# A change to a kernel

A Trainium2 kernel in Tile for eight cores. Each change is traced through the code before it is run; then its result is given, and at the end why.

## The inputs

From the reference program:

~~~python
kernel_name = 'mk_early_fusion_d1_tok_img768_r4_259458'
~~~

The reference program's inputs, by name, type and shape, before any split over the cores:

~~~text
x: bfloat16 [8, 3, 224, 224]
txt: bfloat16 [8, 128, 192]
L0_tok_w: bfloat16 [192, 768]
L0_tok_b: bfloat16 [192]
L0_tok_cls_token: bfloat16 [1, 1, 192]
L0_tok_pos_embedding: bfloat16 [1, 730, 192]
L0_attn_W1: bfloat16 [192, 384]
L0_attn_b1: bfloat16 [384]
L0_attn_W2: bfloat16 [192, 384]
L0_attn_b2: bfloat16 [384]
L0_attn_conv_w: bfloat16 [384, 1, 4]
L0_attn_conv_b: bfloat16 [384]
L0_attn_Wf: bfloat16 [384, 192]
L0_attn_bf: bfloat16 [192]
L0_attn_A: bfloat16 [384, 16]
L0_attn_WB: bfloat16 [384, 16]
L0_attn_bB: bfloat16 [16]
L0_attn_WC: bfloat16 [384, 16]
L0_attn_bC: bfloat16 [16]
L0_attn_WD: bfloat16 [384, 384]
L0_attn_bD: bfloat16 [384]
L0_attn_Dvec: bfloat16 [384]
L0_ffn_phi: bfloat16 [192, 64, 1]
L0_ffn_scale: bfloat16 [1]
L0_ffn_w1: bfloat16 [64, 192, 768]
L0_ffn_b1: bfloat16 [64, 768]
L0_ffn_w2: bfloat16 [64, 768, 192]
L0_ffn_b2: bfloat16 [64, 192]
~~~

## The kernel

This version passes the check below.

~~~python
import concourse.bass as bass
import concourse.tile as tile
from concourse import mybir
from concourse.libnrt import PhysicalAddress, get_dma_mask_from_physical, logical_to_physical_core_id
BF = mybir.dt.bfloat16
F32 = mybir.dt.float32
ACTF = mybir.ActivationFunctionType
OP = mybir.AluOpType
AX = mybir.AxisListType
ET = mybir.EngineType
RG = [list(range(8))]
ALL8 = ("core_a", "core_b", "hbm")
T = 858
D = 192
H = 384
NE = 64
EL = 8
FH = 768
TP = 896
TA = 512
ROWS = (128, 128, 128, 128, 128, 128, 90)
def input_shard_spec():
    return {
        "x": (ALL8, None, None, None),
        "txt": (ALL8, None, None),
        "L0_ffn_w1": (ALL8, None, None),
        "L0_ffn_b1": (ALL8, None),
        "L0_ffn_w2": (ALL8, None, None),
        "L0_ffn_b2": (ALL8, None),
    }
def to_pa(arm, rank):
    logical = arm.logical - arm.logical % 8 + rank
    return PhysicalAddress.from_phys(logical_to_physical_core_id(logical, arm.node_id_4), node_id=arm.node_id_4)
def kernel(tc, ins, outs):
    nc = tc.nc
    with (
        tc.sbuf_pool(name="c", bufs=1) as cp,
        tc.sbuf_pool(name="w", bufs=6) as wp,
        tc.psum_pool(name="ps", bufs=1) as pp,
        nc.allow_low_precision(reason="bf16 activations"),
        tc.manual_schedule(engines={ET.PE, ET.DVE, ET.Activation, ET.Pool, ET.SP}),
    ):
        body(tc, nc, ins, outs[0], cp, wp, pp)
def tok(ap, j):
    if j < 4:
        return ap[:, j:TA:4]
    if j < 6:
        return ap[:, TA + j - 4 : 768 : 2]
    return ap[:, 768:T]
def body(tc, nc, ins, out, cp, wp, pp):
    V, S, G, PE = nc.vector, nc.scalar, nc.gpsimd, nc.tensor
    PSB = {"t": 3, "s": 3, "x": 2}
    ones = cp.tile([128, 128], BF, name="ones")
    V.memset(ones[:], 1.0)
    def ps(tag, dt=F32, fill=0):
        t = pp.tile([128, 512], F32, name="ps_" + tag, tag=tag, bufs=PSB[tag])
        for _ in range(fill):
            PE.matmul(t[:, 0:128], lhsT=ones[:], rhs=ones[:], start=True, stop=True)
        return t[:].bitcast(BF) if dt == BF else t[:]
    def row(ap):
        return ap.rearrange("(o d) -> o d", o=1)
    x_sb = cp.tile([84, 8, 224], BF, name="x_sb")
    tw = cp.tile([96, 2, 768], BF, name="tw")
    P = cp.tile([128, 7, D], BF, name="P")
    clsr = cp.tile([1, 2, D], BF, name="clsr")
    tokb = cp.tile([128, D], BF, name="tokb")
    cwb = cp.tile([128, H, 4], BF, name="cwb")
    cols = cp.tile([128, 3, 3], BF, name="cols")
    cw4 = cp.tile([128, 3, 4], BF, name="cw4")
    W1a = cp.tile([128, H], BF, name="W1a")
    W1b = cp.tile([128, H], BF, name="W1b")
    W2a = cp.tile([128, H], BF, name="W2a")
    W2b = cp.tile([128, H], BF, name="W2b")
    WfX = cp.tile([128, 3, 256], BF, name="WfX")
    bfb = cp.tile([128, D], BF, name="bfb")
    bfc = cp.tile([128, 2], BF, name="bfc")
    phA = cp.tile([128, NE], BF, name="phA")
    phB = cp.tile([64, NE], BF, name="phB")
    scl = cp.tile([128, 1], BF, name="scl")
    w1e = cp.tile([97, EL, 2, FH], BF, name="w1e")
    w2e = cp.tile([128, EL, 6 * D], BF, name="w2e")
    b2r = cp.tile([1, EL, D], BF, name="b2r")
    pos = ins["L0_tok_pos_embedding"]
    txt = ins["txt"]
    col = lambda n: ins[n].rearrange("(k p) -> p k", p=128)
    phi = ins["L0_ffn_phi"].rearrange("d n o -> d (n o)")
    W1, W2, bf = ins["L0_attn_W1"], ins["L0_attn_W2"], ins["L0_attn_bf"]
    nc.sync.dma_start(out=x_sb[:], in_=ins["x"][0].rearrange("c (y i) w -> (c y) i w", i=8))
    nc.scalar.dma_start(out=tw[:], in_=ins["L0_tok_w"].rearrange("(k p) f -> p k f", p=96))
    tiny = cp.tile([1, 8], F32, name="tiny")
    V.memset(tiny[:], 1.0)
    S.sqrt(tiny[:, 6:7], tiny[:, 7:8])
    ident = cp.tile([128, 128], BF, name="ident")
    G.memset(ident[:], 0.0)
    G.affine_select(
        out=ident[:], in_=ident[:], compare_op=OP.not_equal, fill=1.0, base=0,
        pattern=[[-1, 128]], channel_multiplier=1,
    )
    V.memset(P[:, 4:7, :], 0.0)
    nc.sync.dma_start(out=P[:, 0:4, :], in_=pos[0, 0:512, :].rearrange("(p a) d -> p a d", a=4))
    nc.sync.dma_start(out=phA[:], in_=phi[0:128])
    nc.sync.dma_start(out=cwb[:], in_=ins["L0_attn_conv_w"].rearrange("(u c) o k -> u (c o) k", u=1).broadcast_to([128, H, 4]))
    nc.sync.dma_start(out=P[0:96, 4:6, :], in_=pos[0, 512:704, :].rearrange("(p a) d -> p a d", a=2))
    nc.sync.dma_start(out=P[96:109, 4:6, :], in_=pos[0, 704:730, :].rearrange("(p a) d -> p a d", a=2))
    nc.sync.dma_start(out=WfX[:, :, 0:D], in_=ins["L0_attn_Wf"].rearrange("(k p) f -> p k f", p=128))
    nc.sync.dma_start(out=W1a[:], in_=W1[0:128])
    nc.sync.dma_start(out=W1b[0:64], in_=W1[128:192])
    nc.sync.dma_start(out=W1b[64:128], in_=W1[128:192])
    nc.sync.dma_start(out=W2a[:], in_=W2[0:128])
    nc.sync.dma_start(out=W2b[0:64], in_=W2[128:192])
    nc.sync.dma_start(out=W2b[64:128], in_=W2[128:192])
    for i, n in enumerate(("L0_attn_conv_b", "L0_attn_b1", "L0_attn_b2")):
        nc.sync.dma_start(out=cols[:, i, :], in_=col(n))
    nc.sync.dma_start(out=cw4[:], in_=ins["L0_attn_conv_w"].rearrange("(m p) o k -> p m (o k)", p=128))
    nc.sync.dma_start(out=bfb[:], in_=row(bf).broadcast_to([128, D]))
    nc.gpsimd.dma_start(out=tokb[:], in_=row(ins["L0_tok_b"]).broadcast_to([128, D]))
    nc.gpsimd.dma_start(out=phB[:], in_=phi[128:192])
    nc.gpsimd.dma_start(out=clsr[:, 0, :], in_=ins["L0_tok_cls_token"][0])
    nc.gpsimd.dma_start(out=clsr[:, 1, :], in_=pos[0, 0:1, :])
    nc.gpsimd.dma_start(out=P[0:90, 6, :], in_=txt[0, 38:128, :])
    nc.gpsimd.dma_start(out=P[109:112, 4:6, :], in_=txt[0, 0:6, :].rearrange("(p a) d -> p a d", a=2))
    nc.gpsimd.dma_start(out=P[112:128, 4:6, :], in_=txt[0, 6:38, :].rearrange("(p a) d -> p a d", a=2))
    nc.gpsimd.dma_start(out=scl[:], in_=row(ins["L0_ffn_scale"]).broadcast_to([128, 1]))
    nc.sync.dma_start(out=bfc[:, 0:1], in_=bf[0:128].rearrange("(p o) -> p o", o=1))
    nc.sync.dma_start(out=bfc[0:64, 1:2], in_=bf[128:192].rearrange("(p o) -> p o", o=1))
    for q in range(2):
        es = slice(q * 4, q * 4 + 4)
        nc.sync.dma_start(
            out=w1e[0:96, es].rearrange("p e k f -> p (e k) f"),
            in_=ins["L0_ffn_w1"][es].rearrange("e (k p) f -> p (e k) f", p=96),
        )
        nc.sync.dma_start(
            out=w2e[:, es], in_=ins["L0_ffn_w2"][es].rearrange("e (p c) d -> p e (c d)", p=128)
        )
        if q == 0:
            nc.sync.dma_start(out=w1e[96:97, :, 1, :], in_=ins["L0_ffn_b1"].rearrange("(o e) f -> o e f", o=1))
            nc.sync.dma_start(out=b2r[:], in_=ins["L0_ffn_b2"].rearrange("(o e) d -> o e d", o=1))
    mhalf = cp.tile([128, 7], F32, name="mhalf")
    V.memset(mhalf[:], -0.5)
    xA = cp.tile([128, 3 + T], BF, name="xA")
    xB = cp.tile([128, 3 + T], BF, name="xB")
    V.memset(xA[:, 0:3], 0.0)
    V.memset(xB[:, 0:3], 0.0)
    agT = cp.tile([128, 3, TP], BF, name="agT")
    V.memset(agT[:, :, T:], 0.0)
    xr = cp.tile([97, 2, 32, EL], BF, name="xr")
    V.memset(xr[:], 0.0)
    V.memset(xr[96:97, 1, :, :], 1.0)
    h1b = cp.tile([128, 7, 256], BF, name="h1b")
    V.memset(h1b[:, 6, D:], 0.0)
    PT = cp.tile([128, 3, 1 + 28 * 27], BF, name="PT")
    V.memset(PT[:, :, 0:1], 0.0)
    xb = cp.tile([84, 28, 64], BF, name="xb")
    for lo, hi, eng in ((0, 10, V.tensor_copy), (18, 28, S.copy), (10, 18, V.tensor_copy)):
        eng(
            out=xb[:, lo:hi, :].bitcast(F32).rearrange("p b (i j) -> p b i j", i=8),
            in_=x_sb[:].bitcast(F32)[:, :, lo * 4 : hi * 4].rearrange("p i (b j) -> p b i j", j=4),
        )
    twb = cp.tile([96, 2, 6, 128], BF, name="twb")
    for k in range(2):
        (V.tensor_copy, S.copy)[k](
            out=twb[:, k].bitcast(F32).rearrange("p q (x i j) -> p q i x j", x=2, i=8),
            in_=tw[:, k].bitcast(F32).rearrange("p (q i x j) -> p q i x j", q=6, i=8, x=2),
        )
    sqA = cp.tile([128, NE], BF, name="sqA")
    sqB = cp.tile([64, NE], BF, name="sqB")
    G.tensor_tensor(out=sqA[:], in0=phA[:], in1=phA[:], op=OP.mult)
    G.tensor_tensor(out=sqB[:], in0=phB[:], in1=phB[:], op=OP.mult)
    crow = cp.tile([1, D], F32, name="crow")
    G.tensor_tensor(out=crow[:], in0=clsr[:, 0, :], in1=clsr[:, 1, :], op=OP.add)
    W1cA = cp.tile([128, 4, H], BF, name="W1cA")
    W1cB = cp.tile([128, 2, H], BF, name="W1cB")
    cwv = cwb[:].rearrange("p c k -> p k c")
    cwT = cp.tile([128, 4, 128], BF, name="cwT")
    PTv = PT[:, :, 1:].rearrange("p c (y b) -> p c y b", y=28)
    twT = cp.tile([128, 6, D], BF, name="twT")
    def tw_tr(h, eng):
        pt = ps("t", BF)
        for q in range(3):
            for k in range(2):
                PE.transpose(
                    pt[:, q * D + k * 96 : q * D + k * 96 + 96], twb[:, k, h * 3 + q, :], ident[0:96, 0:96]
                )
        eng(out=twT[:, h * 3 : h * 3 + 3, :], in_=pt[:, 0 : 3 * D].rearrange("p (q d) -> p q d", q=3))
    for g, (lo, hi, tag, eng) in enumerate(
        ((0, 9, "s", V.tensor_copy), (9, 18, "s", S.copy), (18, 23, "s", V.tensor_copy), (23, 27, "x", S.copy))
    ):
        pt = ps(tag, BF, fill=25 if g == 0 else 0)
        for bx in range(lo, hi):
            q = bx - lo
            PE.transpose(
                pt[:, q * 84 : q * 84 + 84], xb[:, bx : bx + 2, :].rearrange("p b f -> p (b f)"), ident[0:84, 0:84]
            )
        eng(
            out=PTv[:, :, :, lo:hi],
            in_=pt[:, 0 : (hi - lo) * 84].rearrange("p (b c y) -> p c y b", b=hi - lo, c=3),
        )
    tw_tr(0, V.tensor_copy)
    tw_tr(1, S.copy)
    h1 = cp.tile([128, 7, D], BF, name="h1")
    st = cp.tile([128, 7, 6], F32, name="st")
    mv = cp.tile([128, 7, 2], F32, name="mv")
    rs = cp.tile([128, 7], F32, name="rs")
    sd = cp.tile([128, 7], F32, name="sd")
    xn = cp.tile([128, 7, D], BF, name="xn")
    hp = {}
    def s1_mm(j, fill=0):
        pt = ps("s" if j == 3 else "t", fill=fill)[:, 0:D]
        m = (128, 128, 128, 128, 109, 109, 0)[j]
        base, step = (j, 4) if j < 4 else (TA + j - 4, 2)
        if m < 128:
            PE.matmul(pt, lhsT=ident[:], rhs=P[:, j, :], start=True, stop=(j == 6))
        for c in range(3 if m else 0):
            for dy in range(2):
                s0 = base + dy * 27
                PE.matmul(
                    pt[0:m], lhsT=PT[:, c, s0 : s0 + step * (m - 1) + 1 : step], rhs=twT[:, c * 2 + dy, :],
                    start=(m == 128 and c == 0 and dy == 0), stop=(m < 128 and c == 2 and dy == 1),
                )
        if m == 128:
            PE.matmul(pt, lhsT=ident[:], rhs=P[:, j, :], start=False, stop=True)
        hp[j] = pt
    def s1_st(*js):
        for j in js:
            if j < 4:
                V.bn_stats(st[:, j, :], hp[j])
                S.copy(out=h1[:, j, :], in_=hp[j])
            else:
                V.bn_stats(st[:, j, :], h1[:, j, :])
        for j in js:
            V.bn_aggr(mv[:, j, :], st[:, j, :])
    def s1_rs(lo, hi):
        V.tensor_scalar(out=rs[:, lo:hi], in0=mv[:, lo:hi, 1], scalar1=1e-5, scalar2=None, op0=OP.add)
        G.tensor_tensor(out=rs[:, lo:hi], in0=rs[:, lo:hi], in1=mhalf[:, lo:hi], op=OP.pow)
    def s1_rs_sqrt(lo, hi, meanwhile):
        V.tensor_scalar(out=rs[:, lo:hi], in0=mv[:, lo:hi, 1], scalar1=1e-5, scalar2=None, op0=OP.add)
        S.sqrt(rs[:, lo:hi], rs[:, lo:hi])
        if meanwhile:
            meanwhile()
        V.reciprocal(rs[:, lo:hi], rs[:, lo:hi])
    def s1_hb(b):
        n = 2 if b < 3 else 1
        sl = slice(2 * b, 2 * b + n)
        G.tensor_tensor(
            out=h1b[:, sl, 0:D], in0=h1[:, sl, :], in1=bfb[:].unsqueeze(1).broadcast_to([128, n, D]), op=OP.add
        )
    def s1_norm(j):
        V.tensor_scalar(
            out=xn[:, j, :], in0=h1[:, j, :], scalar1=mv[:, j, 0:1],
            scalar2=rs[:, j : j + 1], op0=OP.subtract, op1=OP.mult,
        )
    def s1_tr(lo, hi, fill=0):
        pa, pb = ps("x", BF, fill), ps("s", BF)
        for j in range(lo, hi):
            c = slice((j - lo) * 128, (j - lo + 1) * 128)
            PE.transpose(pa[:, c], xn[:, j, 0:128], ident[:])
        for j in range(lo, hi):
            c = slice((j - lo) * 128, (j - lo + 1) * 128)
            PE.transpose(pb[0:64, c], xn[:, j, 128:192], ident[:])
        pc = pb[0:64]
        if lo == 0:
            pc = ps("s")[64:128]
            for j in range(4):
                PE.matmul(
                    pc[:, j * 128 : (j + 1) * 128], lhsT=xn[:, j, 128:192], rhs=ident[:], start=(j == 0), stop=(j == 3),
                    tile_position=(0, 64),
                )
        for l, h in ((lo, hi),) if lo == 0 else ((4, 6), (6, 7)):
            t0, n = ((0, 512), None, (512, 256), (768, 90))[l // 2]
            a = h - l
            s0 = (l - lo) * 128
            f = lambda ap: ap[:, s0 : s0 + n].rearrange("p (a q) -> p a q", a=a)
            w = lambda ap, c: ap[:, c + t0 : c + t0 + n].rearrange("p (q a) -> p a q", a=a)
            V.tensor_copy(out=w(xA, 3), in_=f(pa))
            (V.tensor_copy if lo else S.copy)(out=w(xB[0:64], 3), in_=f(pb[0:64]))
            V.tensor_copy(out=w(xB[64:128], 2), in_=f(pc))
    cbt = cp.tile([128, 3], F32, name="cbt")
    b2c = cp.tile([128, 3], F32, name="b2c")
    nb1 = cp.tile([128, 3], F32, name="nb1")
    cw3 = cp.tile([128, 3, 3], F32, name="cw3")
    cv = cp.tile([128, 3, 3], BF, name="cv")
    def conv_w(eng, h0, h1):
        n, hs_ = h1 - h0, slice(h0, h1)
        cw = cwv[:, :, hs_] if eng is G else cwT[:]
        b = lambda w, k: w[:, hs_].unsqueeze(1).broadcast_to([w.shape[0], k, n])
        eng.tensor_tensor(out=W1cA[:, :, hs_], in0=cw, in1=b(W1a[:], 4), op=OP.mult)
        for lo in (0, 64):
            eng.tensor_tensor(
                out=W1cB[lo : lo + 64, :, hs_], in0=cw[lo : lo + 64, lo // 64 : 4 : 2], in1=b(W1b[lo : lo + 64], 2),
                op=OP.mult,
            )
    def conv_bias():
        G.tensor_scalar(out=nb1[:], in0=cols[:, 1, :], scalar1=-1.0, scalar2=None, op0=OP.mult)
        G.tensor_copy(out=cw3[:, 2, :], in_=cw4[:, :, 0])
        G.tensor_tensor(out=cw3[:, 1, :], in0=cw3[:, 2, :], in1=cw4[:, :, 1], op=OP.add)
        G.tensor_tensor(out=cw3[:, 0, :], in0=cw3[:, 1, :], in1=cw4[:, :, 2], op=OP.add)
        G.tensor_tensor(
            out=cv[:].rearrange("p m t -> p t m"), in0=cw3[:], in1=nb1[:].unsqueeze(1).broadcast_to([128, 3, 3]),
            op=OP.mult,
        )
    def conv_cbt():
        G.tensor_tensor(out=cbt[:], in0=cw3[:, 0, :], in1=cw4[:, :, 3], op=OP.add)
        G.tensor_tensor(out=cbt[:], in0=cbt[:], in1=cols[:, 1, :], op=OP.mult)
        G.tensor_tensor(out=cbt[:], in0=cbt[:], in1=cols[:, 0, :], op=OP.add)
    def conv_cols():
        G.tensor_copy(out=cwc[:], in_=cw4[:])
        G.tensor_copy(out=b2c[:], in_=cols[:, 2, :])
    cwc = cp.tile([128, 3, 4], F32, name="cwc")
    gs, act_in = {}, {}
    def s2_mm(items, c0, c1):
        items = [(w, m, tag, c0 - (back[0] if back else 0)) for w, m, tag, *back in items]
        pt = [ps(it[2]) for it in items]
        for p, (w, m, _, c) in zip(pt, items):
            PE.matmul(
                p[:, 0 : c1 - c], lhsT=w[0][:, m * 128 : m * 128 + 128], rhs=xA[:, 3 + c : 3 + c1], start=True, stop=False
            )
        for i, (p, (w, m, _, c)) in enumerate(zip(pt, items)):
            r, o = slice(64 * i, 64 * i + 64), 3 - i
            PE.matmul(
                p[:, 0 : c1 - c], lhsT=w[1][r, m * 128 : m * 128 + 128], rhs=xB[r, o + c : o + c1],
                start=False, stop=True,
            )
        return pt
    A_W, G_W = (W1a, W1b), (W2a, W2b)
    def s2_gsilu(m, p, c0, c1):
        gs[m] = wp.tile([128, 512], BF, name="g_sb")
        S.activation(gs[m][:, 0 : c1 - c0], p[:, 0 : c1 - c0], ACTF.Silu, bias=b2c[:, m : m + 1])
    def s2_g(ms, c0, c1, tag):
        for m, p in zip(ms, s2_mm([(G_W, m, tag) for m in ms], c0, c1)):
            s2_gsilu(m, p, c0, c1)
    as_ = {}
    def s2_silu(m, c0, c1, src):
        as_[m] = wp.tile([128, 512], BF, name="a_sb")
        S.activation(as_[m][:, 0 : c1 - c0], src, ACTF.Silu, bias=cbt[:, m : m + 1])
    def s2_mul(m, c0, c1, eng=V):
        n = c1 - c0
        eng.tensor_tensor(out=agT[:, m, c0:c1], in0=as_[m][:, 0:n], in1=gs[m][:, 0:n], op=OP.mult)
    def s2_a(m, c0, c1, later=False):
        n = c1 - c0
        ms = slice(m * 128, m * 128 + 128)
        pa = ps("s")
        for tap in range(4):
            PE.matmul(
                pa[:, 0:n], lhsT=W1cA[:, tap, ms], rhs=xA[:, c0 + tap : c1 + tap], start=(tap == 0), stop=False
            )
        if c0 == 0:
            PE.matmul(pa[:, 0:3], lhsT=ident[:], rhs=cv[:, m, :], start=False, stop=False)
        for i in range(2):
            PE.matmul(
                pa[:, 0:n], lhsT=W1cB[:, i, ms], rhs=xB[:, c0 + 2 * i : c1 + 2 * i], start=False, stop=(i == 1)
            )
        s2_silu(m, c0, c1, pa[:, 0:n])
        if not later:
            s2_mul(m, c0, c1)
    up, ca = {}, {}
    def s2_u_act(m, i):
        ca.setdefault(m, []).append(cp.tile([128, TA], BF, name=f"ca{m}{i}"))
        sh = 1 - i
        S.activation(ca[m][i][:, sh:], up[m][:, 0 : TA - sh], ACTF.Copy, scale=cwc[:, m, 2 + i : 3 + i])
    def s2_u_dve(m, i):
        t, tap = ca[m][i], 1 - i
        sh = 3 - tap
        if i == 0:
            V.tensor_copy(out=t[:, 0:1], in_=cv[:, m, 0:1])
        else:
            V.tensor_tensor(out=t[:, 1:3], in0=t[:, 1:3], in1=cv[:, m, 1:3], op=OP.add)
        V.scalar_tensor_tensor(
            out=t[:, sh:], in0=up[m][:, 0 : TA - sh], scalar=cwc[:, m, tap : tap + 1], in1=t[:, sh:],
            op0=OP.mult, op1=OP.add,
        )
        if i == 1:
            a, b = ca[m]
            V.tensor_tensor(out=a[:], in0=a[:], in1=b[:], op=OP.add)
    phcA = cp.tile([128, NE], BF, name="phcA")
    phcB = cp.tile([64, NE], BF, name="phcB")
    rn = cp.tile([128, NE], F32, name="rn")
    pm = cp.tile([128, NE], F32, name="pm")
    pn_ = []
    def phi_prep():
        pn = ps("x")
        pn_.append(pn)
        for i, (o, r) in enumerate(((0, sqA), (NE, phA), (0, sqB), (NE, phB))):
            PE.matmul(pn[:, o : o + NE], lhsT=ones[0 : r.shape[0], 0:128], rhs=r[:], start=(i == 0), stop=(i == 3))
        V.tensor_scalar(out=rn[:], in0=pn[:, 0:NE], scalar1=1e-24, scalar2=None, op0=OP.max)
        S.sqrt(rn[:], rn[:])
    def phi_pm():
        S.activation(pm[:], pn_[0][:, NE : 2 * NE], ACTF.Copy, scale=-1.0 / D)
    def phi_mean():
        for w, p, k in ((phcA, phA, 128), (phcB, phB, 64)):
            G.tensor_tensor(out=w[:], in0=pm[0:k], in1=p[:], op=OP.add)
    def phi_inv(h):
        V.reciprocal(rn[:, h * 32 : h * 32 + 32], rn[:, h * 32 : h * 32 + 32])
    def phi_scale():
        G.tensor_scalar(out=rn[:], in0=rn[:], scalar1=scl[:], scalar2=None, op0=OP.mult)
        for w, k in ((phcA, 128), (phcB, 64)):
            G.tensor_tensor(out=w[:], in0=w[:], in1=rn[0:k], op=OP.mult)
    WfTA = cp.tile([128, H], BF, name="WfTA")
    WfTB = cp.tile([64, H], BF, name="WfTB")
    bfp = cp.tile([128, NE], F32, name="bfp")
    wfp = []
    def wf_tr(k):
        if not wfp:
            pa = ps("x", BF)
            wfp.extend((pa, pa[:, 512:1024]))
        d0, d1 = ((0, 128), (128, 192))[k]
        for m in range(3):
            PE.transpose(wfp[k][0 : d1 - d0, m * 128 : m * 128 + 128], WfX[:, m, d0:d1], ident[:])
    def wf_phi():
        pw = ps("x")
        for k, (w, b, ph) in enumerate(((WfTA, bfc[:, 0:1], phcA), (WfTB, bfc[0:64, 1:2], phcB))):
            for m in range(4):
                l = w[:, m * 128 : m * 128 + 128] if m < 3 else b.broadcast_to([b.shape[0], 128])
                PE.matmul(
                    pw[:, m * NE : m * NE + NE], lhsT=l, rhs=ph[:], start=(k == 0 and m == 0), stop=(k == 1 and m == 3)
                )
        wfp.append(pw)
    def wf_phi_out():
        pw = wfp[2]
        o = pw[:, 3 * NE : 4 * NE]
        V.tensor_copy(out=WfX[:, :, D:], in_=pw[:, 0 : 3 * NE].rearrange("p (m e) -> p m e", m=3))
        V.tensor_copy(out=bfp[:], in_=o)
    def u1(lo, hi):
        pu = ps("x")
        for k, (x, ph) in enumerate(((xA, phcA), (xB[0:64], phcB))):
            js = range(4) if lo == 0 else (4, 6, 5)
            for j in js:
                o = pu[0 : ROWS[j], (j - lo) * NE : (j - lo + 1) * NE]
                PE.matmul(
                    o, lhsT=tok(x[:, 3:], j), rhs=ph[:], start=(k == 0 and j == lo), stop=(k == 1 and j == js[-1])
                )
        for j in range(lo, hi):
            k = ROWS[j]
            V.scalar_tensor_tensor(
                out=h1b[0:k, j, D:], in0=pu[0:k, (j - lo) * NE : (j - lo + 1) * NE], scalar=sd[0:k, j : j + 1],
                in1=bfp[0:k], op0=OP.mult, op1=OP.add,
            )
    h2 = cp.tile([128, 7, D], BF, name="h2")
    st2 = cp.tile([128, 7, 6], F32, name="st2")
    mv2 = cp.tile([128, 7, 2], F32, name="mv2")
    s2t = cp.tile([128, 7], F32, name="s2t")
    q2 = cp.tile([128, 7], F32, name="q2")
    xn2 = cp.tile([128, 7, D + 1], BF, name="xn2")
    G.memset(xn2[:, :, D:], 1.0)
    L = cp.tile([128, 7, NE], BF, name="L")
    h2p = {}
    def s3_mm(j, ms):
        if ms[0] == 0:
            h2p[j] = ps({2: "s", 3: "x"}.get(j, "t"))[:, 0:256]
        pt = h2p[j]
        for m in ms:
            l = tok(agT[:, m], j) if j < 6 else agT[:, m, 768:TP]
            PE.matmul(pt, lhsT=l, rhs=WfX[:, m, :], start=(m == 0), stop=(m == 2 and j >= 4))
        if j < 4:
            s3_h1(j, True)
    def s3_h1(j, stop):
        PE.matmul(h2p[j], lhsT=ident[:], rhs=h1b[:, j, :], start=False, stop=stop)
    def s3_stat(lo, hi):
        js = slice(lo, hi)
        for j in range(lo, hi):
            V.bn_stats(st2[:, j, :], h2p[j][:, 0:D])
            S.copy(out=h2[:, j, :], in_=h2p[j][:, 0:D])
        for j in range(lo, hi):
            V.bn_aggr(mv2[:, j, :], st2[:, j, :])
        V.tensor_scalar(
            out=q2[:, js], in0=mv2[:, js, 1], scalar1=float(D), scalar2=1e-24 * 1e-5, op0=OP.mult, op1=OP.max
        )
        G.tensor_tensor(out=s2t[:, js], in0=q2[:, js], in1=mhalf[:, js], op=OP.pow)
    def s3_L(j, act=False):
        if act:
            S.activation(L[:, j, :], h2p[j][:, D:], ACTF.Copy, scale=s2t[:, j : j + 1])
            return
        V.tensor_scalar(out=L[:, j, :], in0=h2p[j][:, D:], scalar1=s2t[:, j : j + 1], scalar2=None, op0=OP.mult)
    def s3_norm(j, eng=V):
        eng.tensor_scalar(
            out=xn2[:, j, 0:D], in0=h2[:, j, :], scalar1=mv2[:, j, 0:1], scalar2=s2t[:, j : j + 1],
            op0=OP.subtract, op1=OP.mult,
        )
    neg = cp.tile([NE, 512], BF, name="neg")
    nmx = cp.tile([NE, 2], F32, name="nmx")
    nmb = cp.tile([NE, 2], BF, name="nmb")
    ff = cp.tile([NE, 1], F32, name="ff")
    G.memset(L[:, 6, :], 0.0)
    dk = cp.tile([128, 7, NE], BF, name="dk")
    xsE = cp.tile([NE, D + 1], BF, name="xsE")
    GR = ((0, 4), (4, 7))
    LT = {}
    def lt(g, fill=0):
        lo, hi = GR[g]
        pt = LT[g] = ps("x", BF, fill)
        for j in range(lo, hi):
            k = ROWS[j]
            PE.transpose(pt[0:NE, (j - lo) * 128 : (j - lo) * 128 + k], L[0:k, j, :], ident[0:k, 0:k])
    def lt_n(g):
        return sum(ROWS[j] for j in range(*GR[g]))
    def lt_max(g):
        src = LT[g][0:NE, 0 : lt_n(g)]
        if g == 0:
            V.tensor_reduce(out=nmb[:, 0:1], in_=src, axis=AX.X, op=OP.max, negate=True)
        else:
            V.tensor_scalar(
                out=neg[:, 0 : lt_n(g)], in0=src, scalar1=-1.0, scalar2=nmx[:, 0:1], op0=OP.mult, op1=OP.min,
                accum_out=nmb[:, 1:2],
            )
    def lt_nmx(g):
        V.tensor_copy(out=nmx[:, g : g + 1], in_=nmb[:, g : g + 1])
    EL_ = {}
    def e_mm(g):
        lo, hi = GR[g]
        if g not in EL_:
            EL_[g] = ps("s")[:, 0 : (hi - lo) * NE]
            PE.matmul(EL_[g], lhsT=ident[:], rhs=L[:, lo:hi, :].rearrange("p j n -> p (j n)"), start=True, stop=False)
            return
        PE.matmul(
            EL_[g], lhsT=nmb[:, g : g + 1].broadcast_to([NE, 128]),
            rhs=ident[0:NE, 0:NE].unsqueeze(1).broadcast_to([NE, hi - lo, NE]), start=False, stop=True,
        )
    def e_exp(g):
        lo, hi = GR[g]
        S.activation(dk[:, lo:hi, :].rearrange("p j n -> p (j n)"), EL_[g], ACTF.Exp)
    def disp2a(fill=0):
        px = ps("s", fill=fill)
        for j in range(4):
            PE.matmul(px[0:NE, 0 : D + 1], lhsT=dk[:, j, :], rhs=xn2[:, j, :], start=(j == 0), stop=(j == 3))
        return px
    def disp2b(fill=0):
        px = ps("s", fill=fill)
        for i, (j, k) in enumerate(((4, 128), (5, 128), (6, 90), (None, NE))):
            for q in (0, 1):
                l, r = (xn2[0:k, j, :], dk[0:k, j, :]) if i < 3 else (xsE[:], ident[0:NE, 0:NE])
                PE.matmul(
                    px[0:97, q * NE : (q + 1) * NE], lhsT=l[:, q * 96 : q * 96 + 97], rhs=r,
                    start=(i == 0 and q == 0), stop=(i == 3 and q == 1),
                )
        return px
    cm = cp.tile([128, 7], F32, name="cm")
    ce = cp.tile([128, 7, NE], F32, name="ce")
    cs = cp.tile([128, 7], F32, name="cs")
    cn = cp.tile([128, 7, NE], BF, name="cn")
    cT = cp.tile([NE, TP], BF, name="cT")
    def b7(ap, g):
        lo, hi = GR[g]
        return ap[:, lo:hi].unsqueeze(2).broadcast_to([128, hi - lo, NE])
    def comb_max(lo, hi):
        V.reduce_max(cm[:, lo:hi], L[:, lo:hi, :], axis=AX.X)
    def comb_sub(g):
        js = slice(*GR[g])
        G.tensor_tensor(out=ce[:, js, :], in0=L[:, js, :], in1=b7(cm, g), op=OP.subtract)
    def comb_exp(g):
        js = slice(*GR[g])
        S.activation(ce[:, js, :], ce[:, js, :], ACTF.Exp)
    def comb2(g, eng):
        js = slice(*GR[g])
        V.reduce_sum(cs[:, js], ce[:, js, :], axis=AX.X)
        V.reciprocal(cs[:, js], cs[:, js])
        eng.tensor_tensor(out=cn[:, js, :], in0=ce[:, js, :], in1=b7(cs, g), op=OP.mult)
    def comb_tr(g, eng, bank):
        lo, hi = GR[g]
        pt = bank.bitcast(BF)
        for j in range(lo, hi):
            PE.transpose(pt[0:NE, (j - lo) * 128 : (j - lo + 1) * 128], cn[:, j, :], ident[:])
        eng(out=cT[:, lo * 128 : hi * 128], in_=pt[0:NE, 0 : (hi - lo) * 128])
    phi_prep()
    def p_add(a, b, k):
        V.tensor_tensor(
            out=P[0:k, a:b, :], in0=P[0:k, a:b, :], in1=tokb[0:k].unsqueeze(1).broadcast_to([k, b - a, D]), op=OP.add
        )
    p_add(0, 4, 128)
    p_add(4, 6, 109)
    phi_inv(0)
    phi_inv(1)
    phi_pm()
    phi_mean()
    S.copy(out=cwT[:], in_=cwv[:, :, 256:384])
    for j in range(4):
        s1_mm(j)
    S.copy(out=hp[0][0:1], in_=crow[:])
    s1_st(0, 1)
    s1_rs(0, 2)
    phi_scale()
    s1_st(2, 3)
    wf_tr(0)
    wf_tr(1)
    s1_mm(4)
    s1_mm(5)
    s1_mm(6)
    S.copy(out=WfTA[:], in_=wfp[0][:, 0:H])
    s1_rs_sqrt(2, 4, lambda: (s1_norm(0), s1_norm(1)))
    S.activation(tiny[:, 0:1], tiny[:, 1:2], ACTF.Silu)
    for j in range(4, 7):
        S.copy(out=h1[:, j, :], in_=hp[j])
    s1_norm(2)
    s1_norm(3)
    V.tensor_copy(out=WfTB[:], in_=wfp[1][0:64, 0:H])
    conv_cols()
    conv_w(G, 0, 128)
    s1_tr(0, 4)
    wf_phi()
    s1_st(4, 5, 6)
    conv_bias()
    s1_rs(4, 7)
    conv_cbt()
    wf_phi_out()
    conv_w(V, 256, 384)
    up[1], g1 = s2_mm([(A_W, 1, "t"), (G_W, 1, "t")], 0, TA)
    s2_u_act(1, 0)
    s2_u_act(1, 1)
    s2_gsilu(1, g1, 0, TA)
    s2_g((0, 2), 0, TA, "s")
    for j in range(4, 7):
        s1_norm(j)
    s2_a(0, 0, TA, later=True)
    s2_u_dve(1, 0)
    s1_tr(4, 7)
    s2_u_dve(1, 1)
    s1_hb(0)
    s1_hb(1)
    s1_hb(2)
    s1_hb(3)
    s2_mul(0, 0, TA, G)
    ya = cp.tile([NE, D], BF, name="ya")
    ys = cp.tile([8, EL, D], BF, name="ys")
    y = cp.tile([128, 8, D], BF, name="y")
    NB = (1, 2, 2, 2)
    P3 = ((0, 4, 128, 0, 4), (4, 6, 128, TA, 2), (6, 8, 45, 768, 2))
    P4 = ((0, 2, 128, 0, 4), (2, 4, 128, 2, 4)) + P3[1:]
    PIECES = (P3, P4, P3, P3)
    yr = [
        [cp.tile([pc[2], nb, pc[1] - pc[0], D], BF, name=f"yr{g}_{i}") for i, pc in enumerate(PIECES[g])]
        for g, nb in enumerate(NB)
    ]
    yall = [t for g in yr for t in g]
    fl = lambda ap: ap.rearrange("p a d -> p (a d)")
    with tc.collective(replica_groups=RG, shared_outs=[xr[:, :, 0:8, :], ya[:]] + [t[:] for t in yall], sems=15) as cc:
        V.reciprocal(sd[:], rs[:])
        s2_a(2, 0, TA)
        ub, g1 = s2_mm([(A_W, 1, "t", 3), (G_W, 1, "t")], TA, T)
        cb = [cp.tile([128, T - TA], BF, name=f"cb{i}") for i in range(2)]
        for i in range(2):
            S.activation(cb[i][:], ub[:, 2 + i : 2 + i + T - TA], ACTF.Copy, scale=cwc[:, 1, 2 + i : 3 + i])
        s2_silu(1, 0, TA, ca[1][0][:])
        for i in range(2):
            V.scalar_tensor_tensor(
                out=cb[i][:], in0=ub[:, 1 - i : 1 - i + T - TA], scalar=cwc[:, 1, 1 - i : 2 - i], in1=cb[i][:],
                op0=OP.mult, op1=OP.add,
            )
        G.tensor_tensor(out=cb[0][:], in0=cb[0][:], in1=cb[1][:], op=OP.add)
        s2_mul(1, 0, TA)
        s2_gsilu(1, g1, TA, T)
        s2_g((0, 2), TA, T, "s")
        s2_a(0, TA, T, later=True)
        u1(0, 4)
        s2_mul(0, TA, T)
        for j in range(4):
            s3_mm(j, (0, 1, 2))
        s2_silu(1, TA, T, cb[0][:])
        s2_mul(1, TA, T, G)
        s3_stat(0, 2)
        s3_stat(2, 4)
        nb2 = cp.tile([128, 4], F32, name="nb2")
        G.tensor_tensor(out=nb2[:], in0=mv2[:, 0:4, 0], in1=s2t[:, 0:4], op=OP.mult)
        G.tensor_scalar(out=nb2[:], in0=nb2[:], scalar1=-1.0, scalar2=None, op0=OP.mult)
        def s3_norm_act(j):
            S.activation(
                xn2[:, j, 0:D], h2[:, j, :], ACTF.Identity, scale=s2t[:, j : j + 1], bias=nb2[:, j : j + 1]
            )
        s3_L(0, act=True)
        s3_L(1, act=True)
        u1(4, 7)
        s2_a(2, TA, T)
        s3_L(2, act=True)
        s3_L(3, act=True)
        s3_norm(0, G)
        S.activation(tiny[:, 2:3], tiny[:, 3:4], ACTF.Exp)
        for j in range(4, 7):
            s3_mm(j, (0, 1))
        for j in range(4, 7):
            s3_h1(j, False)
        for j in range(4, 7):
            s3_mm(j, (2,))
        s3_norm(1)
        comb_max(0, 2)
        s3_stat(4, 5)
        s3_stat(5, 7)
        s3_norm_act(2)
        s3_norm_act(3)
        lt(0)
        e_mm(0)
        lt_max(0)
        s3_L(4)
        comb_max(2, 4)
        comb_sub(0)
        s3_L(5)
        s3_L(6, act=True)
        ps("s", fill=24)
        e_mm(0)
        e_exp(0)
        comb_exp(0)
        s3_norm(4, G)
        lt_nmx(0)
        s3_norm(5)
        ps("s", fill=3)
        lt(1)
        e_mm(1)
        lt_max(1)
        lt_nmx(1)
        px0 = disp2a()
        e_mm(1)
        ps("s", fill=6)
        S.activation(ff[:], nmx[:, 0:1], ACTF.Exp, bias=nmx[:, 1:2], scale=-1.0)
        e_exp(1)
        s3_norm(6)
        V.tensor_scalar(out=xsE[:], in0=px0[0:NE, 0 : D + 1], scalar1=ff[:], scalar2=None, op0=OP.mult)
        comb_max(4, 7)
        comb_sub(1)
        comb_exp(1)
        S.activation(tiny[:, 4:5], tiny[:, 5:6], ACTF.Gelu)
        xsT = cp.tile([97, 2, NE], BF, name="xsT")
        px = disp2b()
        V.tensor_copy(out=xsT[:], in_=px[0:97, 0 : 2 * NE].rearrange("p (k n) -> p k n", k=2))
        inc = cc.remote_dma_broadcast_einops(
            xr[:, :, 0:8, :], xsT[:], remote_sem=cc.sems[0], rearrange="R p k (S e) -> S p k R e"
        )
        cc.wait_inc(cc.sems[0], inc, acquire=[xr[:, :, 0:8, :]])
        def y_lhs(s):
            if s < 6:
                return ident[:], cT[:, s * 128 : (s + 1) * 128], h2[:, s, :]
            return ident[0:90, s - 6 : 90 : 2], cT[:, 768 + s - 6 : T : 2], h2[0:90, 6, :]
        yp = {}
        def y_pre(b):
            yp[b] = ps("t" if b < 3 else "x")
            for i in range(2):
                l, _, r = y_lhs(2 * b + i)
                PE.matmul(yp[b][0 : l.shape[1], i * D : i * D + D], lhsT=l, rhs=r, start=(i == 0), stop=False)
        hs = cp.tile([128, 2, 6, 128], BF, name="hs")
        hT = cp.tile([128, EL, 6, 8], BF, name="hT")
        rt = cp.tile([128, 2], F32, name="rt")
        def l1_sum():
            pt = ps("x")
            for q in range(2):
                for e4 in range(4):
                    PE.matmul(
                        pt[e4 * 32 : e4 * 32 + 32, q : q + 1], lhsT=xr[:, 1, :, q * 4 + e4], rhs=ident[0:97, 96:97],
                        start=(q == 0), stop=(q == 1), tile_position=(0, e4 * 32),
                    )
            V.reciprocal(rt[:], pt[:, 0:2])
        def l1(q, h):
            pt = ps("t")
            for k in range(2):
                for e4 in range(4):
                    e, pr = q * 4 + e4, 96 + k
                    PE.matmul(
                        pt[e4 * 32 : e4 * 32 + 32, 0:384],
                        lhsT=xr[0:pr, k, :, e],
                        rhs=w1e[0:pr, e, k, :].rearrange("k (p c) -> k c p", c=6)[:, 3 * h : 3 * h + 3, :],
                        start=(k == 0), stop=(k == 1), tile_position=(0, e4 * 32),
                    )
            S.activation(
                hs[:, q, 3 * h : 3 * h + 3, :].rearrange("p c f -> p (c f)"), pt[:, 0:384], ACTF.Gelu,
                scale=rt[:, q : q + 1],
            )
        def l1_tr(q, h):
            pt = ps("x" if (q, h) == (0, 0) else "t", BF)
            for i in range(3):
                PE.transpose(pt[:, i * 128 : i * 128 + 128], hs[:, q, 3 * h + i, :], ident[:])
            V.tensor_copy(
                out=hT[:, 4 * q : 4 * q + 4, 3 * h : 3 * h + 3, :].rearrange("p e c b -> p c e b"),
                in_=pt[:, 0:384].rearrange("p (c e b) -> p c e b", c=3, e=4)[:, :, :, 0:8],
            )
        py = {}
        def l2(q, cs_):
            for c in cs_:
                for e4 in range(4):
                    e = q * 4 + e4
                    PE.matmul(
                        py[q][e4 % 2][e4 * 32 : e4 * 32 + 8, 0:D],
                        lhsT=ones[0:1, 0:8] if c == 6 else hT[:, e, c, :],
                        rhs=b2r[:, e, :] if c == 6 else w2e[:, e, c * D : (c + 1) * D],
                        start=(c == 6), stop=(c == 5), tile_position=(0, e4 * 32),
                    )
        def ys_out(q):
            for e4 in range(4):
                e = q * 4 + e4
                (V.tensor_copy if e4 % 2 else S.copy)(out=ys[:, e, :], in_=py[q][e4 % 2][e4 * 32 : e4 * 32 + 8, 0:D])
        py[0] = (ps("s"), ps("s"))
        comb2(0, V)
        comb2(1, V)
        l2(0, (6,))
        ps("t", fill=16)
        py[1] = (ps("s"), ps("x"))
        l2(1, (6,))
        l1_sum()
        l1(0, 0)
        l1(0, 1)
        l1(1, 0)
        l1(1, 1)
        l1_tr(0, 0)
        l1_tr(0, 1)
        l1_tr(1, 0)
        l2(0, (0, 1, 2))
        l1_tr(1, 1)
        l2(0, (3, 4, 5))
        ys_out(0)
        l2(1, (0, 1, 2, 3, 4, 5))
        ys_out(1)
        comb_tr(0, S.copy, ps("s"))
        comb_tr(1, V.tensor_copy, ps("s"))
        inc = cc.remote_dma_broadcast_einops(
            ya[:], ys[:], remote_sem=cc.sems[1], rearrange="R S e d -> S (R e) d"
        )
        cc.wait_inc(cc.sems[1], inc, acquire=[ya[:]])
        for b in range(4):
            y_pre(b)
        for b in range(4):
            k = 128 if b < 3 else 45
            for i in range(2):
                _, l, _ = y_lhs(2 * b + i)
                PE.matmul(yp[b][0:k, i * D : i * D + D], lhsT=l, rhs=ya[:], start=False, stop=(i == 1))
            (S.copy if b % 2 else V.tensor_copy)(
                out=y[0:k, 2 * b : 2 * b + 2, :], in_=yp[b][0:k, 0 : 2 * D].rearrange("p (a d) -> p a d", a=2)
            )
        def store(b0, nb, piece, src, eng=nc.sync):
            lo, hi, k, t0, step = piece
            base, a = (0, t0) if step == 4 else (t0, 0)
            dst = out[b0 : b0 + nb, base : base + k * step, :].rearrange("b (p a) d -> p b a d", a=step)
            eng.dma_start(
                out=dst[:, :, a : a + hi - lo, :].rearrange("p b a d -> p b (a d)"),
                in_=src.rearrange("p b a d -> p b (a d)"),
            )
        def runs(ranks):
            got = []
            for slot, r in enumerate(ranks):
                if got and got[-1][0] + got[-1][2] == r:
                    got[-1][2] += 1
                else:
                    got.append([r, slot, 1])
            return got
        for arm in tc.SwitchCoreId([ET.Pool, ET.SP, ET.Activation]):
            rank = arm.logical % 8
            pas = [to_pa(arm, r) for r in range(8)]
            root = pas[0]
            eng = [p.pnc // 2 for p in pas]
            paths = [[r for r in range(1, 8) if eng[r] == e] for e in (eng[0], 3 - eng[0], eng[0] ^ 1, 3 - (eng[0] ^ 1))]
            mask = [get_dma_mask_from_physical(pas[r].phys, root.phys) if r else 0 for r in range(8)]
            kinds = [(ranks, PIECES[g], yr[g], cc.sems[(2, 5, 9, 12)[g] :]) for g, ranks in enumerate(paths)]
            if rank:
                for ranks, pieces, bufs, sems in kinds:
                    if rank in ranks:
                        for (lo, hi, k, _, _), buf, sem in zip(pieces, bufs, sems):
                            cc.remote_dma(
                                fl(buf[:, ranks.index(rank)]), fl(y[0:k, lo:hi, :]), remote_sem=sem,
                                pid=root.pnc, routing_id=root.rid, dma_engine_mask=mask[rank],
                            )
            else:
                cc.wait_entry_barrier(synchronizes=[yr[0][0][:]])
                for ranks, pieces, bufs, sems in kinds:
                    for buf, sem in zip(bufs, sems):
                        cc.wait_inc(sem, sum(bin(mask[r]).count("1") for r in ranks), acquire=[buf[:]])
                for i, piece in enumerate(P3):
                    lo, hi, k, _, _ = piece
                    store(0, 1, piece, y[0:k, lo:hi, :].unsqueeze(1), nc.scalar if i else nc.sync)
                order = [(0, 0), (1, 0), (0, 1), (1, 1), (0, 2), (1, 2), (1, 3)]
                for g, i in order + [(g, i) for i in range(3) for g in (2, 3)]:
                    for r, slot, n in runs(paths[g]):
                        store(r, n, PIECES[g][i], yr[g][i][:, slot : slot + n], nc.scalar if g == 0 and i else nc.sync)
~~~

## The check

Each version is built for the chip and then run in the instruction-level simulator with its race detector on. The run must end, and the outputs must be finite and agree with the reference within bounds. A version can fail by a data race, a semaphore race, a deadlock, NaN or inf, wrong values, a read of memory that it has not written, or a refusal by the build. The simulator fills memory that was never written with NaN and refuses most reads of bytes that still belong to an earlier tile. Tile gives a tile its slot at its first write; tiles of one tag take their slots in the order in which the code first writes them, while other ready work may be reordered; a deadlock over slots is found when the kernel is built.

## Change 1, to the kernel above

~~~diff
--- before.py
+++ after.py
@@ -552,7 +552,11 @@
         js = slice(*GR[g])
         V.reduce_sum(cs[:, js], ce[:, js, :], axis=AX.X)
         V.reciprocal(cs[:, js], cs[:, js])
-        eng.tensor_tensor(out=cn[:, js, :], in0=ce[:, js, :], in1=b7(cs, g), op=OP.mult)
+        by4 = lambda ap, p: ap[:, js, :].rearrange(p, e=4)
+        eng.tensor_tensor(
+            out=by4(cn, "p j (e r) -> p j r e"), in0=by4(ce, "p j (r e) -> p j r e"),
+            in1=cs[:, js].unsqueeze(2).unsqueeze(3).broadcast_to([128, GR[g][1] - GR[g][0], 16, 4]), op=OP.mult,
+        )
     def comb_tr(g, eng, bank):
         lo, hi = GR[g]
         pt = bank.bitcast(BF)
@@ -618,7 +622,7 @@
     s1_hb(3)
     s2_mul(0, 0, TA, G)
     ya = cp.tile([NE, D], BF, name="ya")
-    ys = cp.tile([8, EL, D], BF, name="ys")
+    ys = [cp.tile([128, 2, D], BF, name=f"ys{i}") for i in range(2)]
     y = cp.tile([128, 8, D], BF, name="y")
     NB = (1, 2, 2, 2)
     P3 = ((0, 4, 128, 0, 4), (4, 6, 128, TA, 2), (6, 8, 45, 768, 2))
@@ -778,17 +782,21 @@
                         start=(c == 6), stop=(c == 5), tile_position=(0, e4 * 32),
                     )
         def ys_out(q):
-            for e4 in range(4):
-                e = q * 4 + e4
-                (V.tensor_copy if e4 % 2 else S.copy)(out=ys[:, e, :], in_=py[q][e4 % 2][e4 * 32 : e4 * 32 + 8, 0:D])
-        py[0] = (ps("s"), ps("s"))
+            V.tensor_copy(out=ys[0][0:72, q, :], in_=py[q][0][0:72, 0:D])
+            S.copy(out=ys[1][0:104, q, :], in_=py[q][1][0:104, 0:D])
+        def py_bank(tag):
+            t = ps(tag)
+            for o in (0, D - 128):
+                PE.matmul(t[:, o : o + 128], lhsT=ones[:], rhs=ones[:], start=True, stop=True)
+            return t
+        py[0] = (py_bank("s"), py_bank("s"))
         comb2(0, V)
-        comb2(1, V)
         l2(0, (6,))
-        ps("t", fill=16)
-        py[1] = (ps("s"), ps("x"))
+        ps("t", fill=3)
+        py[1] = (py_bank("s"), py_bank("x"))
         l2(1, (6,))
         l1_sum()
+        comb2(1, V)
         l1(0, 0)
         l1(0, 1)
         l1(1, 0)
@@ -804,8 +812,12 @@
         ys_out(1)
         comb_tr(0, S.copy, ps("s"))
         comb_tr(1, V.tensor_copy, ps("s"))
-        inc = cc.remote_dma_broadcast_einops(
-            ya[:], ys[:], remote_sem=cc.sems[1], rearrange="R S e d -> S (R e) d"
+        inc = sum(
+            cc.remote_dma_broadcast_einops(
+                ya[e4 * 16 : e4 * 16 + 16], ys[e4 % 2][e4 * 32 : e4 * 32 + 8], remote_sem=cc.sems[1],
+                rearrange="R S q d -> S (R q) d",
+            )
+            for e4 in range(4)
         )
         cc.wait_inc(cc.sems[1], inc, acquire=[ya[:]])
         for b in range(4):
~~~

### Trace

1. Inventory, in diff order.
 - `comb2`: the last multiply writes `cn` through a permuted 4-D view and reads `ce` through another. `cs` is broadcast to [128, n, 16, 4].
 - `ys`: one [8, 8, 192] tile becomes two [128, 2, 192] tiles, `ys0` and `ys1`.
 - `ys_out`: four 8-row copies become one V copy of 72 rows and one S copy of 104 rows.
 - `py_bank`: new; two matmuls of ones fill each py bank in tags "s", "s", "s", "x".
 - `comb2(1, V)` moves after `l1_sum()`; the "t" fill drops from 16 to 3.
 - The ya broadcast becomes four broadcasts on `cc.sems[1]`, with the increments summed.

2. The permutation in `comb2`. The input view `"p j (r e) -> p j r e"` with e=4 gives r=16, so it reads column 4r+e. The output view `"p j (e r) -> p j r e"` writes column 16e+r.
 - First element: r=0, e=0 goes 0 to 0. Middle: r=5, e=2 goes 22 to 37. Last: r=15, e=3 goes 63 to 63.
 - An expert has n = R*8 + q*4 + e4, because `e = q * 4 + e4`. So r = 2R+q, and the new column is 16*e4 + 2R + q.
 - Expert 22 is R=2, q=1, e4=2: 32+4+1 = 37, which agrees.
 - All 64 columns are written once, so `comb_tr` reads no hole in `cn`.

3. Is the new operand legal on V? The views have one partition dimension and three free ones: output steps 64, 1, 16; `ce` steps 64, 4, 1; `cs` steps 1, 0, 0. The Trainium skill gives this instruction three 3-D patterns, with the partitions carried separately as a channel count. Three free dimensions fit. Both inputs are fp32 in SBUF starting at partition 0, so no quadrant mismatch arises. `GR[g][1] - GR[g][0]` is 4 or 3, matching `js`.

4. Does ya receive the same order? For each e4 the destination is `ya[e4 * 16 : e4 * 16 + 16]` and the source `ys[e4 % 2][e4 * 32 : e4 * 32 + 8]`, of shape [8, 2, 192] = S, q, d. The rule `"R S q d -> S (R q) d"` puts sender R's part q at row 2R+q.
 - The ya row is therefore 16*e4 + 2R + q, the row of `cT` found in step 2.
 - e4=0 fills rows 0–15, e4=1 rows 16–31, e4=3 rows 48–63; all 64 are covered without overlap.
 - `cT` meets only `rhs=ya[:]` in the final loop; `y_pre` uses h2. No reader expects the old order.

5. Which rows hold the results? `l2` writes `py[q][e4 % 2][e4 * 32 : e4 * 32 + 8, 0:D]`. Bank 0 holds rows 0–7 and 64–71; bank 1 holds rows 32–39 and 96–103. The copies keep the partition number: `[0:72]` reaches row 71 and `[0:104]` reaches row 103. The broadcast sources are `ys0` rows 0–7 and 64–71, and `ys1` rows 32–39 and 96–103. Both q planes are written by the calls `ys_out(0)` and `ys_out(1)`, so every source byte is written.

6. The copies also read rows that `l2` never writes, such as 8–63 of bank 0. Who writes those? `for o in (0, D - 128)` gives o=0 and o=64: columns 0–127 and 64–191, on all 128 partitions through `lhsT=ones[:]`. Their union is columns 0–191, exactly `0:D`. The values are 128, finite.
 - The second matmul has `start=True`. Could it undo columns 0–63? The PSUM page says that such a start clears bits over the zero region and leaves data that the matmul does not write readable. The data survives.

7. Does the fill leak into the sums? `l2(q, (6,))` has `start=(c == 6)`, and comes first in each used quadrant. It clears the bits of that quadrant and overwrites rows e4*32 to +7, columns 0–191, with the bias. Terms c=0..5 add to those rows.
 - e4=0 and e4=2 share bank 0 in quadrants 0 and 2; e4=1 and 3 share bank 1 in quadrants 1 and 3. A start in one quadrant leaves the other's bits alone.
 - Both `py_bank` calls for a q precede its bias matmuls on PE, where matmuls run in program order.

8. PSUM slots: can the earlier first writes close a cycle? Order in "s": px0, fill, px, py[0][0], py[0][1], py[1][0], then the two comb_tr banks.
 - px is freed by the `xsT` copy, earlier on V; px0 is freed by the `xsE` copy, also earlier. The three py tiles fit the three slots.
 - The first comb_tr bank needs a slot released after `ys_out(0)`, and the second one more; both come after `ys_out` in code.
 - Order in "x": lt(0), lt(1), py[1][1], l1_sum, l1_tr(0,0), y_pre(3). lt(0) and lt(1) are freed by their V reductions before this point; l1_sum by the `rt` reciprocal. py[1][1] holds one slot until `ys_out(1)`, while the other serves l1_tr. No wait points backwards.
 - The "t" fill tile has no reader, so three fills in place of sixteen change only timing.

9. `comb2(1, V)` now follows `V.reciprocal(rt[:], pt[:, 0:2])`, which depends on the arrival of xr. Does anything before that arrival need cn group 1? Its only reader is `comb_tr(1, ...)`, after `ys_out(1)`. Each core sends `xsT` before its own l1_sum, so the arrival does not depend on comb2. The V queue resumes with comb2(1) and then the l1_tr copies; no cycle forms.

10. Bank conflicts in `ys_out`: V reads `py[q][0]` and S reads `py[q][1]`, which are separate tiles and so separate banks. PE may at that time write py[1], again other banks. The wider row ranges overlap `l2` writes in the same tile, and the full-tile dependency covers c=5 before the copy. The last l2(0) call is `(3, 4, 5)`, issued before `ys_out(0)`.

11. Semaphore: four broadcasts post to `cc.sems[1]`, and `inc = sum(...)` is what one `cc.wait_inc(cc.sems[1], inc, acquire=[ya[:]])` awaits. Only the full total means that all four landed, and no intermediate wait exists that a subset could satisfy. Every core runs the same four calls, so the expected count is symmetric. The other sems begin at 2 and end at 14, within `sems=15`, so index 1 is shared with nothing. The acquire covers all ya rows. The inside of the broadcast helper is not printed; its acceptance of 16-row destinations is open, though sliced shared outputs are used by `buf[:, ranks.index(rank)]`.

12. Space: ys was 8*192*2 = 3072 bytes per partition; two tiles of 768 bytes make 1536. SBUF use shrinks.

13. Weighing. The riskiest new access is the wide PSUM read in `ys_out`, closed by `for o in (0, D - 128)` in `py_bank`. The second risk is the split broadcast with its unseen helper; its sum and row maps agree. No printed line yields a fault, so the forecast is that the version passes.

Verdict before the run: it passes the check (chance of passing: 83 in 100).

### Result

The version passed the check.

## Why change 1 passed

A near version read memory that it had not written, or went out of bounds:

~~~text
concourse.bass_interp.WorkerFailure: Worker process crashed during simulation: 1 (exit code 1), 2 (exit code 1), 3 (exit code 1), 4 (exit code 1), 5 (exit code 1), 6 (exit code 1), 7 (exit code 1), 8 (exit code 1)
Worker 1 raised RuntimeError: Attempt to read data for psum tensor ps_s_811 (id: 53) accessed memory that's potentially conflicting with
- ps_s_627 (line 56, id: 36)
- ps_s_761 (line 56, id: 46)
- ps_s_773 (line 56, 
~~~

From that version to this one:

~~~diff
--- before.py
+++ after.py
@@ -785,9 +785,14 @@
             V.tensor_copy(out=ys[0][0:72, q, :], in_=py[q][0][0:72, 0:D])
             S.copy(out=ys[1][0:104, q, :], in_=py[q][1][0:104, 0:D])
-        py[0] = (ps("s"), ps("s"))
+        def py_bank(tag):
+            t = ps(tag)
+            for o in (0, D - 128):
+                PE.matmul(t[:, o : o + 128], lhsT=ones[:], rhs=ones[:], start=True, stop=True)
+            return t
+        py[0] = (py_bank("s"), py_bank("s"))
         comb2(0, V)
         l2(0, (6,))
-        ps("t", fill=9)
-        py[1] = (ps("s"), ps("x"))
+        ps("t", fill=3)
+        py[1] = (py_bank("s"), py_bank("x"))
         l2(1, (6,))
         l1_sum()
~~~

The easiest place to break is `ys_out`. It copies `py[q][0][0:72, 0:D]` and `py[q][1][0:104, 0:D]`, while `l2` writes only rows 0–7 and 64–71 of the first bank and rows 32–39 and 96–103 of the second. The rows between are copied too, although no broadcast sends them.

`py_bank` keeps this right. Its two matmuls of ones start at columns 0 and 64, are 128 columns wide and cover all 128 partitions, so columns 0–191 of each new tile are written before any read. The bias matmul then has `start=(c == 6)`, so the 128s left by the fill do not enter the sums: the PSUM page says such a matmul clears the bits and overwrites.

The near version had plain `ps("s")` and `ps("x")` there. Its run stopped with a read of `ps_s_811` that met bytes of `ps_s_627`, `ps_s_761` and `ps_s_773`. The message names the tile read and not the instruction. The py banks are the only tiles of tag "s" that the repair changes, and only `ys_out` reads them, so the reader is a copy there. Between the versions only the fill of the banks and the "t" count of 9 or 3 differ, and that "t" tile has no reader.

The deciding rule is the check's: most reads of bytes that still belong to an earlier tile are refused, and the copies in `ys_out` are such reads. The message confirms it.

The trace in hindsight. The forecast was right. Step 6 decided it: it asked who writes the unused rows and closed the question with `for o in (0, D - 128)`, columns 0–127 and 64–191, which together are `0:D`. Step 7 closed the leak of the fill into the sums. One premise is false but harmless: step 11 says that the other semaphores begin at 2, while `cc.sems[0]` carries the `xsT` broadcast. Index 1 is still shared with nothing. The pass settles, for the simulator, the doubt left open in step 11 over 16-row broadcast destinations inside an unprinted helper; that step had leaned on `buf[:, ranks.index(rank)]`, which is a slice for another call. It also settles that the four-part count on `cc.sems[1]` and the slot order of step 8 hold there. Behaviour on a chip was not run.

To carry over. When several narrow PSUM copies are merged into one that spans partition gaps, check that every row and column read was written under the new tile's name, and that the first real matmul of each result overwrites the fill in the rows of that result.
